# A change to a kernel

A Trainium2 kernel in Tile for eight cores. Each change is traced through the code before it is run; then its result is given, and at the end why.

## The inputs

From the reference program:

~~~python
kernel_name = 'mk_recurrent_d2_jaxref_r8_aeaab0'
~~~

The reference program's inputs, by name, type and shape, before any split over the cores:

~~~text
L0_attn_hidden_states: bfloat16 [2, 512, 256]
L0_attn_Wq: bfloat16 [256, 256]
L0_attn_Wk: bfloat16 [256, 64]
L0_attn_Wv: bfloat16 [256, 64]
L0_attn_Wo: bfloat16 [256, 256]
L0_ffn_w_gate_up: bfloat16 [2048, 256]
L0_ffn_w_down: bfloat16 [256, 1024]
L1_attn_W_in: bfloat16 [768, 256]
L1_attn_b_in: bfloat16 [768]
L1_attn_W_out: bfloat16 [256, 256]
L1_attn_b_out: bfloat16 [256]
L1_ffn_router_w: bfloat16 [256, 8]
L1_ffn_gate_w: bfloat16 [8, 256, 512]
L1_ffn_up_w: bfloat16 [8, 256, 512]
L1_ffn_down_w: bfloat16 [8, 512, 256]
~~~

## The kernel

This version passes the check below.

~~~python
import numpy as np
import ml_dtypes
from concourse import mybir
import concourse.bass as bass
BF = mybir.dt.bfloat16
F32 = mybir.dt.float32
F16 = mybir.dt.float16
U32 = mybir.dt.uint32
ALU = mybir.AluOpType
AX = mybir.AxisListType
ACTF = mybir.ActivationFunctionType
ENG = mybir.EngineType
THETA = 10000.0
def input_shard_spec():
    return {"L0_attn_hidden_states": ("core_a", None, None)}
def _tables():
    f0 = 1.0 / THETA ** (np.arange(0, 8, 2, dtype=np.float32) / 8.0)
    pos = np.arange(512, dtype=np.float32)
    ang = pos[:, None] * np.repeat(f0, 2)[None, :]
    sg8 = np.where(np.arange(8) % 2 == 0, -1.0, 1.0)[None, :]
    cs0 = np.concatenate([np.cos(ang), np.ones((512, 8)), np.sin(ang) * sg8], axis=1).astype(np.float32)
    f1 = 1.0 / THETA ** (np.arange(0, 128, 2, dtype=np.float32) / 128.0)
    a1 = pos[:, None] * np.repeat(f1, 2)[None, :]
    c1, s1 = np.cos(a1), np.sin(a1) * np.where(np.arange(128) % 2 == 0, -1.0, 1.0)[None, :]
    own = np.zeros((8, 128, 4 * 128 + 8), np.float32)
    for r in range(8):
        t = slice((r % 4) * 128, (r % 4) * 128 + 128)
        own[r, :, 0:128] = c1[t].T
        own[r, :, 128:256] = s1[t].T
        own[r, :, 256:384] = c1[t]
        own[r, :, 384:512] = s1[t]
        own[r, :, 512 + (r // 4) * 4: 516 + (r // 4) * 4] = 1.0
    cst = np.zeros((128, 128 + 8), np.float32)
    cst[:, 0:128] = np.eye(128)
    cst[:, 128:136] = np.arange(8)[None, :]
    bf = ml_dtypes.bfloat16
    return cs0, own.reshape(8 * 128, 520).astype(bf), cst.astype(bf)
def kernel(tc, ins, outs):
    nc = tc.nc
    V, A, G, T, S = nc.vector, nc.scalar, nc.gpsimd, nc.tensor, nc.sync
    cs0_np, own_np, cst_np = _tables()
    cs0_d = nc.inline_tensor(cs0_np, name="cs0_tab")
    own_d = nc.inline_tensor(own_np, name="own_tab")
    cst_d = nc.inline_tensor(cst_np, name="cst_tab")
    x = ins["L0_attn_hidden_states"][:, :, :].rearrange("b s d -> (b s) d")
    out = outs[0]
    with tc.sbuf_pool(name="c", bufs=1) as cp, tc.sbuf_pool(name="w", bufs=2) as wp, \
            tc.psum_pool(name="ps", bufs=1) as pp, \
            tc.manual_schedule(engines={ENG.PE, ENG.Activation, ENG.DVE, ENG.Pool, ENG.SP}):
        bank = {"S": 4, "T": 3, "mo": 1}
        def ps(tag, shape, dt=F32):
            return pp.tile(shape, dt, name=tag, tag=tag, bufs=bank[tag])
        xb = cp.tile([128, 4, 256], BF, name="xb")
        S.dma_start(out=xb[:], in_=x.rearrange("(a p) d -> p a d", p=128))
        xT = cp.tile([128, 2, 512], BF, name="xT")
        S.dma_start_transpose(out=xT[:], in_=x)
        wkv = cp.tile([128, 2, 160], BF, name="wkv")
        wq = cp.tile([128, 2, 384], BF, name="wq")
        A.dma_start(out=wkv[:, :, 0:64], in_=ins["L0_attn_Wk"].rearrange("(k p) c -> p k c", p=128))
        A.dma_start(out=wkv[:, :, 96:160], in_=ins["L0_attn_Wv"].rearrange("(k p) c -> p k c", p=128))
        A.dma_start(out=wq[:, :, 0:256], in_=ins["L0_attn_Wq"].rearrange("(k p) c -> p k c", p=128))
        cst = cp.tile([128, 136], BF, name="cst")
        S.dma_start(out=cst[:], in_=cst_d[:, :])
        rpk = cp.tile([128, 4, 24], F32, name="rpk")
        S.dma_start(out=rpk[:], in_=cs0_d[:, :].rearrange("(a p) c -> p a c", p=128))
        wguT = cp.tile([128, 2, 2048], BF, name="wguT")
        wgu = ins["L0_ffn_w_gate_up"]
        for c in range(2):
            for g in (0, 1024):
                S.dma_start_transpose(out=wguT[:, :, g + c * 512:g + c * 512 + 512], in_=wgu[g + c * 512:g + c * 512 + 512, :])
        wdT = cp.tile([128, 8, 256], BF, name="wdT")
        S.dma_start_transpose(out=wdT[:], in_=ins["L0_ffn_w_down"][:, :])
        winT = cp.tile([128, 2, 768], BF, name="winT")
        S.dma_start_transpose(out=winT[:], in_=ins["L1_attn_W_in"][:, :])
        woT = cp.tile([128, 2, 256], BF, name="woT")
        S.dma_start_transpose(out=woT[:], in_=ins["L1_attn_W_out"][:, :])
        wo = cp.tile([128, 2, 256], BF, name="wo")
        S.dma_start(out=wo[:], in_=ins["L0_attn_Wo"].rearrange("(k p) c -> p k c", p=128))
        bpad = cp.tile([1, 1024 + 128], BF, name="bpad")
        S.dma_start(out=bpad[0:1, 0:768], in_=ins["L1_attn_b_in"].rearrange("(o n) -> o n", o=1))
        S.dma_start(out=bpad[0:1, 768:1024], in_=ins["L1_attn_b_out"].rearrange("(o n) -> o n", o=1))
        rw = cp.tile([128, 2, 8], BF, name="rw")
        S.dma_start(out=rw[:], in_=ins["L1_ffn_router_w"].rearrange("(k p) e -> p k e", p=128))
        pids = S.partition_id()
        own = cp.tile([128, 520], BF, name="own")
        S.dma_start(out=own[:], in_=own_d[bass.ds(pids * 128, 128), :])
        gw = [cp.tile([128, 2, 512], BF, name=f"gw{e}") for e in range(8)]
        uw = [cp.tile([128, 2, 512], BF, name=f"uw{e}") for e in range(8)]
        dw = [cp.tile([128, 4, 256], BF, name=f"dw{e}") for e in range(8)]
        for e in range(8):
            S.dma_start(out=gw[e][:], in_=ins["L1_ffn_gate_w"][e].rearrange("(k p) i -> p k i", p=128))
            S.dma_start(out=uw[e][:], in_=ins["L1_ffn_up_w"][e].rearrange("(k p) i -> p k i", p=128))
            S.dma_start(out=dw[e][:], in_=ins["L1_ffn_down_w"][e].rearrange("(k p) i -> p k i", p=128))
        idb = cst[:, 0:128]
        dum = cp.tile([128, 8], F32, name="dum")
        V.memset(dum[:], 0.0)
        meanw = cp.tile([128, 128], BF, name="meanw")
        V.memset(meanw[:], 1.0 / 256)
        zz = cp.tile([128, 512], BF, name="zz")
        V.memset(zz[:], 0.0)
        onesb = cp.tile([1, 128], BF, name="onesb")
        V.memset(onesb[:], 1.0)
        mhalf = cp.tile([128, 4], F32, name="mhalf")
        V.memset(mhalf[:], -0.5)
        kx = cp.tile([128, 16, 64], BF, name="kx")
        V.memset(kx[:], 0.0)
        V.memset(kx[:, :, 48:49], 1.0)
        negm = cp.tile([128, 8, 128], BF, name="negm")
        V.memset(negm[:], 0.0)
        qx = cp.tile([128, 2, 4, 2, 64], BF, name="qx")
        G.memset(qx[:], 0.0)
        ve = cp.tile([128, 4, 4, 33], BF, name="ve")
        G.memset(ve[:], 1.0)
        pidv = V.partition_id()
        own_v = pidv % 4
        A.activation(dum[:, 0:4], dum[:, 4:8], ACTF.Silu)
        def warm(n, tag):
            wt = ps(tag, [128, 512])
            for _ in range(n):
                T.matmul(wt[:], lhsT=meanw[:], rhs=zz[:], start=True, stop=True)
        warm(7, "S")
        pidp = T.partition_id()
        for w, lo, n in ((wkv, 64, 4), (wq, 256, 16)):
            for o in range(2):
                G.tensor_copy(w[:, :, lo + o:lo + n * 8:2].rearrange("p k (h d) -> p k h d", d=4),
                              w[:, :, 0:n * 16].rearrange("p k (h d) -> p k h d", d=16)[:, :, :, 1 - o:8:2])
        ssq = cp.tile([128, 4], F32, name="ssq")
        for i in range(4):
            sqd = wp.tile([128, 256], BF, name=f"sqd{i % 2}")
            if i % 2:
                A.activation(sqd[:], xb[:, i, :], ACTF.Square, scale=1.0 / 16, accum_out=ssq[:, i:i + 1])
            else:
                V.scalar_tensor_tensor(out=sqd[:], in0=xb[:, i, :], scalar=1.0 / 256, in1=xb[:, i, :], op0=ALU.mult, op1=ALU.mult, accum_out=ssq[:, i:i + 1])
        xo = cp.tile([128, 256], BF, name="xo")
        V.tensor_copy(xo[:].unsqueeze(1), xb[:, bass.ds(own_v, 1), :])
        mps = ps("mo", [128, 4])
        for i in range(4):
            for k in range(2):
                T.matmul(mps[:, i:i + 1], lhsT=xT[:, k, i * 128:(i + 1) * 128], rhs=meanw[:, 0:1], start=k == 0, stop=k == 1)
        csk = ps("S", [128, 160])
        for k in range(2):
            T.matmul(csk[:], lhsT=meanw[:], rhs=wkv[:, k, :], start=k == 0, stop=k == 1)
        kvp = [ps("T", [128, 2, 160]) for _ in range(2)]
        for i in range(4):
            for k in range(2):
                T.matmul(kvp[i // 2][:, i % 2, :], lhsT=xT[:, k, i * 128:(i + 1) * 128], rhs=wkv[:, k, :], start=k == 0, stop=k == 1)
        csq = ps("S", [128, 384])
        for k in range(2):
            T.matmul(csq[:], lhsT=meanw[:], rhs=wq[:, k, :], start=k == 0, stop=k == 1)
        qps = ps("S", [128, 384])
        for k in range(2):
            T.matmul(qps[:], lhsT=xT[:, k, bass.ds((pidp % 4) * 128, 128)], rhs=wq[:, k, :], start=k == 0, stop=k == 1)
        warm(5, "S")
        cs = cp.tile([128, 160], F32, name="cs")
        A.activation(cs[:], csk[:], ACTF.Copy, scale=256.0)
        cq = cp.tile([128, 384], F32, name="cq")
        A.activation(cq[:], csq[:], ACTF.Copy, scale=256.0)
        nm = cp.tile([128, 4], F32, name="nm")
        V.tensor_scalar(out=nm[:], in0=mps[:], scalar1=-1.0, scalar2=None, op0=ALU.mult)
        m2 = cp.tile([128, 4], F32, name="m2")
        V.scalar_tensor_tensor(out=m2[:], in0=nm[:], scalar=-1.0, in1=nm[:], op0=ALU.mult, op1=ALU.mult)
        var = cp.tile([128, 4], F32, name="var")
        V.scalar_tensor_tensor(out=var[:], in0=ssq[:], scalar=1e-5, in1=m2[:], op0=ALU.add, op1=ALU.add)
        rs = cp.tile([128, 4], F32, name="rs")
        G.tensor_tensor(out=rs[:], in0=var[:], in1=mhalf[:], op=ALU.pow)
        nmo = cp.tile([128, 1], F32, name="nmo")
        V.tensor_copy(nmo[:], nm[:, bass.ds(own_v, 1)])
        kvu = cp.tile([128, 4, 96], F32, name="kvu")
        for i in range(4):
            V.scalar_tensor_tensor(out=kvu[:, i, :], in0=cs[:, 0:96], scalar=nm[:, i:i + 1], in1=kvp[i // 2][:, i % 2, 0:96], op0=ALU.mult, op1=ALU.add)
        nmr = cp.tile([128, 4], F32, name="nmr")
        V.tensor_tensor(out=nmr[:], in0=nm[:], in1=rs[:], op=ALU.mult)
        own2 = cp.tile([128, 2], F32, name="own2")
        V.tensor_copy(own2[:, 0:1], rs[:, bass.ds(own_v, 1)])
        V.tensor_copy(own2[:, 1:2], nmr[:, bass.ds(own_v, 1)])
        rk = cp.tile([128, 4, 24], F32, name="rk")
        V.tensor_tensor(out=rk[:], in0=rpk[:], in1=rs[:].unsqueeze(2).broadcast_to([128, 4, 24]), op=ALU.mult)
        qu = cp.tile([128, 384], F32, name="qu")
        V.scalar_tensor_tensor(out=qu[:], in0=cq[:], scalar=nmo[:], in1=qps[:], op0=ALU.mult, op1=ALU.add)
        rq = cp.tile([128, 24], F32, name="rq")
        V.tensor_scalar(out=rq[:].unsqueeze(1), in0=rk[:, bass.ds(own_v, 1), :], scalar1=0.25, scalar2=None, op0=ALU.mult)
        xn = cp.tile([128, 256], F32, name="xn")
        xh = cp.tile([128, 2, 256], BF, name="xh")
        A.activation(xn[:], xo[:], ACTF.Identity, scale=own2[:, 0:1], bias=own2[:, 1:2])
        A.copy(xh[:, 0, :], xn[:])
        G.tensor_tensor(out=xh[:, 1, :], in0=xn[:], in1=xh[:, 0, :], op=ALU.subtract)
        vr = cp.tile([128, 4, 64], F32, name="vr")
        for i in range(4):
            A.activation(vr[:, i, :], kvp[i // 2][:, i % 2, 96:160], ACTF.Copy, scale=rs[:, i:i + 1])
        kn = cp.tile([128, 4, 4, 16], F32, name="kn")
        ks = cp.tile([128, 4, 4, 8], F32, name="ks")
        V.tensor_tensor(out=kn[:], in0=kvu[:, :, 0:64].rearrange("p t (v d) -> p t v d", d=16), in1=rk[:, :, 0:16].unsqueeze(2).broadcast_to([128, 4, 4, 16]), op=ALU.mult)
        V.tensor_tensor(out=ks[:], in0=kvu[:, :, 64:96].rearrange("p t (v d) -> p t v d", d=8), in1=rk[:, :, 16:24].unsqueeze(2).broadcast_to([128, 4, 4, 8]), op=ALU.mult)
        qn = cp.tile([128, 16, 16], F32, name="qn")
        qs = cp.tile([128, 16, 8], F32, name="qs")
        V.tensor_tensor(out=qn[:], in0=qu[:, 0:256].rearrange("p (h d) -> p h d", d=16), in1=rq[:, 0:16].unsqueeze(1).broadcast_to([128, 16, 16]), op=ALU.mult)
        V.tensor_tensor(out=kn[:, :, :, 0:8], in0=kn[:, :, :, 0:8], in1=ks[:], op=ALU.add)
        V.tensor_tensor(out=qs[:], in0=qu[:, 256:384].rearrange("p (h d) -> p h d", d=8), in1=rq[:, 16:24].unsqueeze(1).broadcast_to([128, 16, 8]), op=ALU.mult)
        knf = kn[:].rearrange("p t v d -> p (t v) d")
        qxf = qx[:].rearrange("p a j u c -> p (a j) (u c)")
        qv = [qn[:, vp * 8:vp * 8 + 8, :].rearrange("p (u j) d -> p j u d", u=2) for vp in range(2)]
        A.copy(kx[:, :, 0:16], knf)
        G.tensor_copy(kx[:, :, 16:32], kx[:, :, 0:16])
        V.tensor_tensor(out=qn[:, :, 0:8], in0=qn[:, :, 0:8], in1=qs[:], op=ALU.add)
        V.tensor_tensor(out=kx[:, :, 32:48], in0=knf, in1=kx[:, :, 0:16], op=ALU.subtract)
        for vp in range(2):
            A.copy(qx[:, vp, :, :, 0:16], qv[vp])
            G.tensor_copy(qx[:, vp, :, :, 32:48], qx[:, vp, :, :, 0:16])
            V.tensor_tensor(out=qx[:, vp, :, :, 16:32], in0=qv[vp], in1=qx[:, vp, :, :, 0:16], op=ALU.subtract)
        vn = cp.tile([128, 4, 64], F32, name="vn")
        G.tensor_tensor(out=vn[:], in0=cs[:, 96:160].unsqueeze(1).broadcast_to([128, 4, 64]), in1=nmr[:].unsqueeze(2).broadcast_to([128, 4, 64]), op=ALU.mult)
        G.tensor_tensor(out=vn[:], in0=vn[:], in1=vr[:], op=ALU.add)
        vv = vn[:].rearrange("p t (v d) -> p t v d", v=4)
        G.tensor_copy(ve[:, :, :, 0:16], vv)
        G.tensor_tensor(out=ve[:, :, :, 16:32], in0=vv, in1=ve[:, :, :, 0:16], op=ALU.subtract)
        xhT = cp.tile([128, 4, 128], BF, name="xhT")
        h0 = cp.tile([128, 2, 8, 128], BF, name="h0")
        def ffn(c):
            g = ps("T", [128, 4, 128])
            for s in range(4):
                o = (s // 2) * 1024 + (c * 2 + s % 2) * 128
                for u in range(4):
                    T.matmul(g[:, s, :], lhsT=wguT[:, u % 2, o:o + 128], rhs=xhT[:, u, :], start=u == 0, stop=u == 3)
            sg = wp.tile([128, 2, 128], F32, name="sg")
            A.activation(sg[:], g[:, 0:2, :], ACTF.Silu)
            us = wp.tile([128, 2, 128], F32, name="us")
            A.copy(us[:], g[:, 2:4, :])
            hf = wp.tile([128, 2, 128], F32, name="hf")
            G.tensor_tensor(out=hf[:], in0=sg[:], in1=us[:], op=ALU.mult)
            cc = slice(c * 2, c * 2 + 2)
            G.tensor_copy(h0[:, 0, cc, :], hf[:])
            G.tensor_tensor(out=h0[:, 1, cc, :], in0=hf[:], in1=h0[:, 0, cc, :], op=ALU.subtract)
        xhp = ps("mo", [128, 4, 128], BF)
        for u in range(2):
            for k in range(2):
                T.transpose(xhp[:, u * 2 + k, :], xh[:, u, k * 128:(k + 1) * 128], idb)
        A.copy(xhT[:], xhp[:])
        kT = cp.tile([128, 2, 512], BF, name="kT")
        kxf = kx[:].rearrange("p (t v) c -> p t (v c)", v=4)
        qT = cp.tile([128, 8, 128], BF, name="qT")
        q2 = cp.tile([128, 8, 128], BF, name="q2")
        atT = cp.tile([128, 2, 2, 128], BF, name="atT")
        rc = cp.tile([128, 16], F32, name="rc")
        af = cp.tile([128, 16, 16], F32, name="af")
        ah = cp.tile([128, 2, 2, 128], BF, name="ah")
        sS, opsT, pT = {}, {}, {}
        mo = [None]
        def strip(u):
            return slice(64 * u, 64 * u + 64)
        def kqT(vp):
            ktp = ps("S", [128, 512], BF)
            for t in range(4):
                T.transpose(ktp[:, t * 128:(t + 1) * 128], kxf[:, t, vp * 128:(vp + 1) * 128], idb)
            A.copy(kT[:, vp, :], ktp[:])
            qtp = ps("S", [128, 4, 128], BF)
            for j in range(4):
                T.transpose(qtp[:, j, :], qxf[:, vp * 4 + j, :], idb)
            (A.copy if vp else V.tensor_copy)(qT[:, vp * 4:vp * 4 + 4, :], qtp[:])
        def Smm(w):
            if w > 7:
                return
            for u in range(2):
                sS[w, u] = ps("S", [128, 512])
                T.matmul(sS[w, u][:], lhsT=qT[strip(u), w, :], rhs=kT[strip(u), w // 4, :], start=True, stop=True, tile_position=(64 * u, 0))
        def mx(w, u):
            if w > 7:
                return
            V.tensor_reduce(out=negm[:, w, 64 * u + 48:64 * u + 49], in_=sS[w, u][:], axis=AX.X, op=ALU.max, negate=True)
        def aug(w):
            if w > 7:
                return
            if mo[0] is None:
                mo[0] = ps("mo", [128, 512])
            mp = mo[0][:, 384:512]
            T.matmul(mp, lhsT=idb, rhs=qT[:, w, :], start=True, stop=False)
            T.matmul(mp, lhsT=negm[:, w, :], rhs=idb, start=False, stop=True)
            A.copy(q2[:, w, :], mp)
        sT = {}
        def st(w):
            if w > 7:
                return
            sT[w] = [ps("T", [128, 4, 128]) for _ in range(2)]
            for t in range(4):
                for u in range(2):
                    T.matmul(sT[w][u][:, t, :], lhsT=kT[strip(u), w // 4, t * 128:(t + 1) * 128], rhs=q2[strip(u), w, :], start=True, stop=True, tile_position=(64 * u, 0))
        def ex(w, u):
            pT[w, u] = wp.tile([128, 4, 128], F16, name="pT", tag="pT", bufs=6)
            A.activation(pT[w, u][:], sT[w][u][:], ACTF.Exp)
        def pv(w):
            if w < 0:
                return
            vp, j = w // 4, w % 4
            if j == 0:
                opsT[vp] = mo[0][:, 0:264].rearrange("p (h c) -> p h c", c=33)
            for u in range(2):
                for t in range(4):
                    T.matmul(opsT[vp][:, u * 4 + j, :], lhsT=pT[w, u][:, t, :], rhs=ve[:, t, vp * 2 + u, :], start=t == 0, stop=t == 3)
        def norm(vp):
            o = opsT[vp]
            hs = slice(vp * 8, vp * 8 + 8)
            V.reciprocal(rc[:, hs], o[:, :, 32])
            V.tensor_reduce(out=af[:, hs, :], in_=o[:, :, 0:32].rearrange("p h (s d) -> p h d s", s=2), axis=AX.X, op=ALU.add)
            E = V if vp else G
            E.tensor_tensor(out=af[:, hs, :], in0=af[:, hs, :], in1=rc[:, hs].unsqueeze(2).broadcast_to([128, 8, 16]), op=ALU.mult)
            avf = af[:, hs, :].rearrange("p h d -> p (h d)")
            E.tensor_copy(ah[:, vp, 0, :], avf)
            E.tensor_tensor(out=ah[:, vp, 1, :], in0=avf, in1=ah[:, vp, 0, :], op=ALU.subtract)
        def normT(vp):
            tp = ps("S", [128, 2, 128], BF)
            for u in range(2):
                T.transpose(tp[:, u, :], ah[:, vp, u, :], idb)
            (V.tensor_copy if vp else A.copy)(atT[:, vp], tp[:])
        f0 = [None]
        def down(c):
            if c == 0:
                f0[0] = ps("S", [128, 256])
            for b in (c * 2, c * 2 + 1):
                for u in range(2):
                    T.matmul(f0[0][:], lhsT=h0[:, u, b, :], rhs=wdT[:, b, :], start=u + b == 0, stop=u == 1 and b == 7)
        ffn(0)
        kqT(0)
        Smm(0)
        ffn(1)
        kqT(1)
        Smm(1)
        mx(0, 0)
        mx(0, 1)
        ffn(2)
        aug(0)
        mx(1, 0)
        ffn(3)
        A.activation(dum[:, 0:4], dum[:, 4:8], ACTF.Exp)
        Smm(2)
        mx(1, 1)
        st(0)
        aug(1)
        for w in range(8):
            mx(w + 2, 0)
            mx(w + 2, 1)
            ex(w, 0)
            Smm(w + 3)
            st(w + 1)
            ex(w, 1)
            aug(w + 2)
            pv(w)
            if w == 3:
                norm(0)
            if w == 5:
                normT(0)
            if w == 6:
                for c in range(4):
                    down(c)
        A.activation(dum[:, 0:4], dum[:, 4:8], ACTF.Silu)
        norm(1)
        s0 = ps("S", [128, 256])
        for u in range(2):
            T.matmul(s0[:], lhsT=atT[:, 0, u, :], rhs=wo[:, 0, :], start=u == 0, stop=False)
        g0 = cp.tile([128, 256], F32, name="g0")
        A.activation(g0[:], f0[0][:], ACTF.Silu)
        normT(1)
        for u in range(2):
            T.matmul(s0[:], lhsT=atT[:, 1, u, :], rhs=wo[:, 1, :], start=False, stop=u == 1)
        x1 = cp.tile([128, 256], F32, name="x1")
        V.tensor_tensor(out=x1[:], in0=s0[:], in1=g0[:], op=ALU.mult)
        V.tensor_tensor(out=x1[:], in0=x1[:], in1=xo[:], op=ALU.add)
        st1 = cp.tile([128, 6], F32, name="st1")
        mv1 = cp.tile([128, 2], F32, name="mv1")
        rs1 = cp.tile([128, 1], F32, name="rs1")
        V.bn_stats(out=st1[:], in_=x1[:])
        V.bn_aggr(out=mv1[:], in_=st1[:])
        V.tensor_scalar(out=rs1[:], in0=mv1[:, 1:2], scalar1=1e-5, scalar2=None, op0=ALU.add)
        G.tensor_tensor(out=rs1[:], in0=rs1[:], in1=mhalf[:, 0:1], op=ALU.pow)
        xn1 = cp.tile([128, 256], BF, name="xn1")
        V.tensor_scalar(out=xn1[:], in0=x1[:], scalar1=mv1[:, 0:1], scalar2=rs1[:], op0=ALU.subtract, op1=ALU.mult)
        t1 = ps("S", [128, 2, 128], BF)
        for k in range(2):
            T.transpose(t1[:, k, :], xn1[:, k * 128:(k + 1) * 128], idb)
        x1T = cp.tile([128, 2, 128], BF, name="x1T")
        A.copy(x1T[:], t1[:])
        xnf = cp.tile([128, 256], F32, name="xnf")
        V.tensor_scalar(out=xnf[:], in0=x1[:], scalar1=mv1[:, 0:1], scalar2=rs1[:], op0=ALU.subtract, op1=ALU.mult)
        xl1 = cp.tile([128, 256], BF, name="xl1")
        V.tensor_tensor(out=xl1[:], in0=xnf[:], in1=xn1[:], op=ALU.subtract)
        l1T = cp.tile([128, 2, 128], BF, name="l1T")
        acc = cp.tile([128, 256], F32, name="acc")
        mk = cp.tile([128, 8], F32, name="mk")
        gps, ups, hhs = {}, {}, {}
        def GU(e):
            gps[e], ups[e] = ps("S", [128, 4, 128]), ps("T", [128, 4, 128])
            for p, w in ((gps[e], gw[e]), (ups[e], uw[e])):
                for b in range(4):
                    for k in range(2):
                        T.matmul(p[:, b, :], lhsT=w[:, k, b * 128:(b + 1) * 128], rhs=x1T[:, k, :], start=k == 0, stop=k == 1)
            sg = wp.tile([128, 4, 128], BF, name="sg1")
            A.activation(sg[:], gps[e][:], ACTF.Silu)
            hhs[e] = wp.tile([128, 4, 128], BF, name="hh")
            V.tensor_tensor(out=hhs[e][:], in0=ups[e][:], in1=sg[:], op=ALU.mult)
        dop = {}
        def D(e):
            dop[e] = ps("S", [128, 256])
            for b in range(4):
                T.matmul(dop[e][:], lhsT=hhs[e][:, b, :], rhs=dw[e][:, b, :], start=b == 0, stop=b == 3)
        def ACC(e):
            if e == 0:
                V.tensor_scalar(out=acc[:], in0=dop[e][:], scalar1=mk[:, 0:1], scalar2=None, op0=ALU.mult)
            else:
                V.scalar_tensor_tensor(out=acc[:], in0=dop[e][:], scalar=mk[:, e:e + 1], in1=acc[:], op0=ALU.mult, op1=ALU.add)
        GU(0)
        t2 = ps("T", [128, 2, 128], BF)
        for k in range(2):
            T.transpose(t2[:, k, :], xl1[:, k * 128:(k + 1) * 128], idb)
        V.tensor_copy(l1T[:], t2[:])
        kv = ps("mo", [128, 512])
        for k in range(2):
            T.matmul(kv[:], lhsT=x1T[:, k, :], rhs=winT[:, k, 256:768], start=k == 0, stop=False)
        T.matmul(kv[:], lhsT=onesb[:], rhs=bpad[0:1, 256:768], start=False, stop=True)
        lg = ps("T", [128, 8])
        for u, z in enumerate((x1T, l1T)):
            for k in range(2):
                T.matmul(lg[:], lhsT=z[:, k, :], rhs=rw[:, k, :], start=u + k == 0, stop=u + k == 2)
        lgs = cp.tile([128, 8], F32, name="lgs")
        V.tensor_copy(lgs[:], lg[:])
        mxv = cp.tile([128, 8], F32, name="mxv")
        V.max(out=mxv[:], in_=lgs[:])
        mi = cp.tile([128, 8], U32, name="mi")
        V.max_index(out=mi[:], in_max=mxv[:], in_values=lgs[:])
        mif = cp.tile([128, 1], F32, name="mif")
        V.tensor_copy(mif[:], mi[:, 0:1])
        pr = cp.tile([128, 1], F32, name="pr")
        A.activation(pr[:], mxv[:, 0:1], ACTF.Tanh, scale=0.5)
        ksq = cp.tile([128, 256], BF, name="ksq")
        ss = cp.tile([128, 1], F32, name="ss")
        A.activation(ksq[:], kv[:, 0:256], ACTF.Square, accum_out=ss[:])
        vt = cp.tile([128, 256], BF, name="vt")
        A.copy(vt[:], kv[:, 256:512])
        wb = cp.tile([128, 1], BF, name="wb")
        G.tensor_scalar(out=ss[:], in0=ss[:], scalar1=1e-24, scalar2=None, op0=ALU.max)
        G.tensor_tensor(out=wb[:], in0=ss[:], in1=mhalf[:, 0:1], op=ALU.pow)
        GU(1)
        V.tensor_scalar(out=pr[:], in0=pr[:], scalar1=0.5, scalar2=0.5, op0=ALU.mult, op1=ALU.add)
        V.tensor_scalar(out=mk[:], in0=cst[:, 128:136], scalar1=mif[:], scalar2=pr[:], op0=ALU.is_equal, op1=ALU.mult)
        D(0)
        vs = cp.tile([128, 128], BF, name="vs")
        vc = cp.tile([128, 128], BF, name="vc")
        G.tensor_tensor(out=vs[:], in0=vt[:, 0:128], in1=own[:, 384:512], op=ALU.mult)
        G.tensor_tensor(out=vc[:], in0=vt[:, 0:128], in1=own[:, 256:384], op=ALU.mult)
        p1 = cp.tile([128, 256], BF, name="p1")
        p2 = cp.tile([128, 128], BF, name="p2")
        ACC(0)
        V.tensor_tensor(out=p1[:, 128:256], in0=kv[:, 128:256], in1=vt[:, 128:256], op=ALU.mult)
        V.tensor_tensor(out=p2[:, 0:128:2], in0=kv[:, 1:128:2], in1=vs[:, 0:128:2], op=ALU.mult)
        V.tensor_tensor(out=p2[:, 1:128:2], in0=kv[:, 0:128:2], in1=vs[:, 1:128:2], op=ALU.mult)
        V.tensor_tensor(out=p1[:, 0:128], in0=kv[:, 0:128], in1=vc[:], op=ALU.mult)
        GU(2)
        aps = ps("mo", [128, 2])
        T.matmul(aps[:, 0:1], lhsT=p1[:, 0:128], rhs=wb[:], start=True, stop=False)
        T.matmul(aps[:, 0:1], lhsT=p2[:], rhs=wb[:], start=False, stop=True)
        T.matmul(aps[:, 1:2], lhsT=p1[:, 128:256], rhs=wb[:], start=True, stop=True)
        D(1)
        am = cp.tile([128, 2], F32, name="am")
        V.tensor_copy(am[:], aps[:])
        ACC(1)
        aall = cp.tile([128, 8, 2], F32, name="aall")
        with tc.collective(replica_groups=[list(range(8))], shared_outs=[aall[:]], sems=1) as cc:
            (recv,) = cc.sems
            inc = cc.remote_dma_broadcast_einops(aall[:], am[:], remote_sem=recv, repeat="R p f -> S p R f")
            cc.wait_inc(recv, inc, acquire=[aall[:]])
        wqs = cp.tile([128, 2, 128], BF, name="wqs")
        G.tensor_copy(wqs[:, :, 0:128:2], winT[:, :, 1:128:2])
        G.tensor_copy(wqs[:, :, 1:128:2], winT[:, :, 0:128:2])
        G.tensor_copy(bpad[0:1, 1024:1152:2], bpad[0:1, 1:128:2])
        G.tensor_copy(bpad[0:1, 1025:1152:2], bpad[0:1, 0:128:2])
        GU(3)
        D(2)
        ACC(2)
        GU(4)
        D(3)
        ACC(3)
        qq = ps("T", [128, 3, 128])
        for i, (w, b) in enumerate(((lambda k: winT[:, k, 0:128], bpad[0:1, 0:128]), (lambda k: winT[:, k, 128:256], bpad[0:1, 128:256]), (lambda k: wqs[:, k, :], bpad[0:1, 1024:1152]))):
            for k in range(2):
                T.matmul(qq[:, i, :], lhsT=w(k), rhs=x1T[:, k, :], start=k == 0, stop=False)
            T.matmul(qq[:, i, :], lhsT=b, rhs=onesb[:], start=False, stop=True)
        qr = cp.tile([128, 2, 128], BF, name="qr")
        qt = cp.tile([128, 2, 128], BF, name="qt")
        V.tensor_tensor(out=qt[:, 0, :], in0=qq[:, 0, :], in1=own[:, 0:128], op=ALU.mult)
        V.tensor_tensor(out=qt[:, 1, :], in0=qq[:, 2, :], in1=own[:, 128:256], op=ALU.mult)
        A.copy(qr[:, 1, :], qq[:, 1, :])
        V.tensor_tensor(out=qr[:, 0, :], in0=qt[:, 0, :], in1=qt[:, 1, :], op=ALU.add)
        GU(5)
        D(4)
        ACC(4)
        GU(6)
        D(5)
        ACC(5)
        asum = cp.tile([128, 2], F32, name="asum")
        atmp = cp.tile([128, 8, 2], F32, name="atmp")
        V.tensor_tensor(out=atmp[:], in0=aall[:], in1=own[:, 512:520].unsqueeze(2).broadcast_to([128, 8, 2]), op=ALU.mult)
        V.tensor_reduce(out=asum[:], in_=atmp[:].rearrange("p r f -> p f r"), axis=AX.X, op=ALU.add)
        qa = cp.tile([128, 2, 128], BF, name="qa")
        for k in range(2):
            V.tensor_scalar(out=qa[:, k, :], in0=qr[:, k, :], scalar1=asum[:, k:k + 1], scalar2=None, op0=ALU.mult)
        GU(7)
        D(6)
        ACC(6)
        yp = ps("mo", [128, 256])
        T.matmul(yp[:], lhsT=idb, rhs=xn1[:], start=True, stop=False)
        T.matmul(yp[:], lhsT=onesb[:], rhs=bpad[0:1, 768:1024], start=False, stop=False)
        for k in range(2):
            T.matmul(yp[:], lhsT=qa[:, k, :], rhs=woT[:, k, :], start=False, stop=k == 1)
        D(7)
        ACC(7)
        g1 = cp.tile([128, 256], F32, name="g1")
        A.activation(g1[:], acc[:], ACTF.Silu)
        fin = cp.tile([128, 256], F32, name="fin")
        V.tensor_tensor(out=fin[:], in0=yp[:], in1=g1[:], op=ALU.mult)
        res = cp.tile([128, 256], BF, name="res")
        V.tensor_tensor(out=res[:], in0=fin[:], in1=x1[:], op=ALU.add)
        every = cp.tile([128, 8, 256], BF, name="every")
        with tc.collective(replica_groups=[list(range(8))], shared_outs=[every[:]], sems=1) as cc:
            (recv,) = cc.sems
            inc = cc.remote_dma_broadcast_einops(every[:], res[:], remote_sem=recv, repeat="R p f -> S p R f")
            cc.wait_inc(recv, inc, acquire=[every[:]])
        S.dma_start(out=out.rearrange("b s d -> (b s) d").rearrange("(r p) f -> p r f", p=128), in_=every[:])
~~~

## The check

Each version is built for the chip and then run in the instruction-level simulator with its race detector on. The run must end, and the outputs must be finite and agree with the reference within bounds. A version can fail by a data race, a semaphore race, a deadlock, NaN or inf, wrong values, a read of memory that it has not written, or a refusal by the build. The simulator fills memory that was never written with NaN and refuses most reads of bytes that still belong to an earlier tile. Tile gives a tile its slot at its first write; tiles of one tag take their slots in the order in which the code first writes them, while other ready work may be reordered; a deadlock over slots is found when the kernel is built.

## Change 1, to the kernel above

~~~diff
--- before.py
+++ after.py
@@ -50,6 +50,10 @@
         bank = {"S": 4, "T": 3, "mo": 1}
         def ps(tag, shape, dt=F32):
             return pp.tile(shape, dt, name=tag, tag=tag, bufs=bank[tag])
+        pidp = T.partition_id()
+        dum = cp.tile([128, 8], F32, name="dum")
+        V.memset(dum[:], 0.0)
+        A.activation(dum[:, 0:4], dum[:, 4:8], ACTF.Silu)
         xb = cp.tile([128, 4, 256], BF, name="xb")
         S.dma_start(out=xb[:], in_=x.rearrange("(a p) d -> p a d", p=128))
         xT = cp.tile([128, 2, 512], BF, name="xT")
@@ -92,12 +96,10 @@
             S.dma_start(out=uw[e][:], in_=ins["L1_ffn_up_w"][e].rearrange("(k p) i -> p k i", p=128))
             S.dma_start(out=dw[e][:], in_=ins["L1_ffn_down_w"][e].rearrange("(k p) i -> p k i", p=128))
         idb = cst[:, 0:128]
-        dum = cp.tile([128, 8], F32, name="dum")
-        V.memset(dum[:], 0.0)
         meanw = cp.tile([128, 128], BF, name="meanw")
         V.memset(meanw[:], 1.0 / 256)
         zz = cp.tile([128, 512], BF, name="zz")
-        V.memset(zz[:], 0.0)
+        V.memset(zz[:], 1.0)
         onesb = cp.tile([1, 128], BF, name="onesb")
         V.memset(onesb[:], 1.0)
         mhalf = cp.tile([128, 4], F32, name="mhalf")
@@ -113,13 +115,11 @@
         G.memset(ve[:], 1.0)
         pidv = V.partition_id()
         own_v = pidv % 4
-        A.activation(dum[:, 0:4], dum[:, 4:8], ACTF.Silu)
         def warm(n, tag):
             wt = ps(tag, [128, 512])
             for _ in range(n):
                 T.matmul(wt[:], lhsT=meanw[:], rhs=zz[:], start=True, stop=True)
-        warm(7, "S")
-        pidp = T.partition_id()
+        warm(6, "S")
         for w, lo, n in ((wkv, 64, 4), (wq, 256, 16)):
             for o in range(2):
                 G.tensor_copy(w[:, :, lo + o:lo + n * 8:2].rearrange("p k (h d) -> p k h d", d=4),
@@ -140,17 +140,17 @@
         csk = ps("S", [128, 160])
         for k in range(2):
             T.matmul(csk[:], lhsT=meanw[:], rhs=wkv[:, k, :], start=k == 0, stop=k == 1)
+        csq = ps("S", [128, 384])
+        for k in range(2):
+            T.matmul(csq[:], lhsT=meanw[:], rhs=wq[:, k, :], start=k == 0, stop=k == 1)
         kvp = [ps("T", [128, 2, 160]) for _ in range(2)]
         for i in range(4):
             for k in range(2):
                 T.matmul(kvp[i // 2][:, i % 2, :], lhsT=xT[:, k, i * 128:(i + 1) * 128], rhs=wkv[:, k, :], start=k == 0, stop=k == 1)
-        csq = ps("S", [128, 384])
-        for k in range(2):
-            T.matmul(csq[:], lhsT=meanw[:], rhs=wq[:, k, :], start=k == 0, stop=k == 1)
         qps = ps("S", [128, 384])
         for k in range(2):
             T.matmul(qps[:], lhsT=xT[:, k, bass.ds((pidp % 4) * 128, 128)], rhs=wq[:, k, :], start=k == 0, stop=k == 1)
-        warm(5, "S")
+        warm(4, "S")
         cs = cp.tile([128, 160], F32, name="cs")
         A.activation(cs[:], csk[:], ACTF.Copy, scale=256.0)
         cq = cp.tile([128, 384], F32, name="cq")
@@ -181,9 +181,14 @@
         V.tensor_scalar(out=rq[:].unsqueeze(1), in0=rk[:, bass.ds(own_v, 1), :], scalar1=0.25, scalar2=None, op0=ALU.mult)
         xn = cp.tile([128, 256], F32, name="xn")
         xh = cp.tile([128, 2, 256], BF, name="xh")
-        A.activation(xn[:], xo[:], ACTF.Identity, scale=own2[:, 0:1], bias=own2[:, 1:2])
-        A.copy(xh[:, 0, :], xn[:])
+        G.tensor_scalar(out=xn[:], in0=xo[:], scalar1=own2[:, 0:1], scalar2=own2[:, 1:2], op0=ALU.mult, op1=ALU.add)
+        A.activation(xh[:, 0, :], xo[:], ACTF.Identity, scale=own2[:, 0:1], bias=own2[:, 1:2])
         G.tensor_tensor(out=xh[:, 1, :], in0=xn[:], in1=xh[:, 0, :], op=ALU.subtract)
+        xhT = cp.tile([128, 4, 128], BF, name="xhT")
+        xhp = ps("mo", [128, 4, 128], BF)
+        for u in range(2):
+            for k in range(2):
+                T.transpose(xhp[:, u * 2 + k, :], xh[:, u, k * 128:(k + 1) * 128], idb)
         vr = cp.tile([128, 4, 64], F32, name="vr")
         for i in range(4):
             A.activation(vr[:, i, :], kvp[i // 2][:, i % 2, 96:160], ACTF.Copy, scale=rs[:, i:i + 1])
@@ -200,6 +205,7 @@
         qxf = qx[:].rearrange("p a j u c -> p (a j) (u c)")
         qv = [qn[:, vp * 8:vp * 8 + 8, :].rearrange("p (u j) d -> p j u d", u=2) for vp in range(2)]
         A.copy(kx[:, :, 0:16], knf)
+        A.copy(xhT[:], xhp[:])
         G.tensor_copy(kx[:, :, 16:32], kx[:, :, 0:16])
         V.tensor_tensor(out=qn[:, :, 0:8], in0=qn[:, :, 0:8], in1=qs[:], op=ALU.add)
         V.tensor_tensor(out=kx[:, :, 32:48], in0=knf, in1=kx[:, :, 0:16], op=ALU.subtract)
@@ -213,7 +219,6 @@
         vv = vn[:].rearrange("p t (v d) -> p t v d", v=4)
         G.tensor_copy(ve[:, :, :, 0:16], vv)
         G.tensor_tensor(out=ve[:, :, :, 16:32], in0=vv, in1=ve[:, :, :, 0:16], op=ALU.subtract)
-        xhT = cp.tile([128, 4, 128], BF, name="xhT")
         h0 = cp.tile([128, 2, 8, 128], BF, name="h0")
         def ffn(c):
             g = ps("T", [128, 4, 128])
@@ -223,18 +228,16 @@
                     T.matmul(g[:, s, :], lhsT=wguT[:, u % 2, o:o + 128], rhs=xhT[:, u, :], start=u == 0, stop=u == 3)
             sg = wp.tile([128, 2, 128], F32, name="sg")
             A.activation(sg[:], g[:, 0:2, :], ACTF.Silu)
-            us = wp.tile([128, 2, 128], F32, name="us")
-            A.copy(us[:], g[:, 2:4, :])
             hf = wp.tile([128, 2, 128], F32, name="hf")
-            G.tensor_tensor(out=hf[:], in0=sg[:], in1=us[:], op=ALU.mult)
+            if c < 2:
+                us = wp.tile([128, 2, 128], F32, name="us")
+                A.copy(us[:], g[:, 2:4, :])
+                G.tensor_tensor(out=hf[:], in0=sg[:], in1=us[:], op=ALU.mult)
+            else:
+                V.tensor_tensor(out=hf[:], in0=g[:, 2:4, :], in1=sg[:], op=ALU.mult)
             cc = slice(c * 2, c * 2 + 2)
             G.tensor_copy(h0[:, 0, cc, :], hf[:])
             G.tensor_tensor(out=h0[:, 1, cc, :], in0=hf[:], in1=h0[:, 0, cc, :], op=ALU.subtract)
-        xhp = ps("mo", [128, 4, 128], BF)
-        for u in range(2):
-            for k in range(2):
-                T.transpose(xhp[:, u * 2 + k, :], xh[:, u, k * 128:(k + 1) * 128], idb)
-        A.copy(xhT[:], xhp[:])
         kT = cp.tile([128, 2, 512], BF, name="kT")
         kxf = kx[:].rearrange("p (t v) c -> p t (v c)", v=4)
         qT = cp.tile([128, 8, 128], BF, name="qT")
@@ -251,11 +254,11 @@
             ktp = ps("S", [128, 512], BF)
             for t in range(4):
                 T.transpose(ktp[:, t * 128:(t + 1) * 128], kxf[:, t, vp * 128:(vp + 1) * 128], idb)
-            A.copy(kT[:, vp, :], ktp[:])
+            (V.tensor_copy if vp else A.copy)(kT[:, vp, :], ktp[:])
             qtp = ps("S", [128, 4, 128], BF)
             for j in range(4):
                 T.transpose(qtp[:, j, :], qxf[:, vp * 4 + j, :], idb)
-            (A.copy if vp else V.tensor_copy)(qT[:, vp * 4:vp * 4 + 4, :], qtp[:])
+            V.tensor_copy(qT[:, vp * 4:vp * 4 + 4, :], qtp[:])
         def Smm(w):
             if w > 7:
                 return
@@ -321,35 +324,34 @@
         kqT(0)
         Smm(0)
         ffn(1)
-        kqT(1)
         Smm(1)
         mx(0, 0)
         mx(0, 1)
+        aug(0)
+        kqT(1)
+        Smm(2)
         ffn(2)
-        aug(0)
         mx(1, 0)
+        mx(1, 1)
+        st(0)
         ffn(3)
         A.activation(dum[:, 0:4], dum[:, 4:8], ACTF.Exp)
-        Smm(2)
-        mx(1, 1)
-        st(0)
-        aug(1)
         for w in range(8):
             mx(w + 2, 0)
             mx(w + 2, 1)
             ex(w, 0)
+            pv(w - 1)
+            aug(w + 1)
             Smm(w + 3)
             st(w + 1)
             ex(w, 1)
-            aug(w + 2)
-            pv(w)
-            if w == 3:
+            if w == 4:
                 norm(0)
-            if w == 5:
+            if w == 6:
                 normT(0)
-            if w == 6:
                 for c in range(4):
                     down(c)
+        pv(7)
         A.activation(dum[:, 0:4], dum[:, 4:8], ACTF.Silu)
         norm(1)
         s0 = ps("S", [128, 256])
~~~

### Trace

1. Hunks in order.
   - `pidp`, `dum`, its memset and the Silu warm-up move to the top.
   - `zz` becomes 1.0. `warm(7, "S")` becomes `warm(6, "S")`.
   - `csq` goes before `kvp`; the second warm becomes 4 matmuls.
   - `xn` is computed on Pool by `tensor_scalar`, and `xh[:, 0, :]` directly by ACT from `xo`. The `xhp` transposes (tag "mo") move up, with `A.copy(xhT[:], xhp[:])` after the `kx` copy.
   - `ffn(c)` for c >= 2 uses a VectorE multiply that reads PSUM `g`.
   - `kqT`: `kT` for vp=1 and both `qT` copies go to VectorE.
   - The lead-in and head loop are reordered: `aug` by w+1, `pv` by w-1, `norm(0)` at w=4, `normT(0)` at w=6, and a final `pv(7)`.

2. Early moves. `dum[:, 4:8]` is written by `V.memset(dum[:], 0.0)` before the Silu reads it. `pidp` is still defined before `qps` uses it. `zz` is read only by `warm`, whose PSUM tile nobody reads, so 1.0 reaches no output.

3. Does moving `csq` disturb tag "S" (4 banks)? First writes are warm, csk, csq, qps, warm. The order within the tag is unchanged. The fifth needs the first warm bank, which has no reader to wait for. `csq` needs the Pool-made columns of `wq`, and those copies are traced before it.

4. Is the new `xn` legal and right? `G.tensor_scalar(out=xn[:], in0=xo[:], scalar1=own2[:, 0:1], scalar2=own2[:, 1:2], ...)` has SBUF operands only, and both scalars are fp32 [128,1]. `own2` is filled by two VectorE copies before it. ACT computes scale*in+bias with a single rounding (the Trainium skill, "ScalarE: Activation LUTs"), so its bf16 high part may differ by a rounding from that of `xn`. The low part is `xn - xh[:, 0, :]`, so the sum still reconstructs `xn`.

5. `xhp` early: "mo" has one bank, and `mps` is released by the `nm` read. PE order is warm(4), four transposes, ffn(0). `idb` is defined well before. ACT order is cs, cq, xh, four vr, kx, xhT. None of those before xhT needs PE work placed after the transposes. The names `xhT` and `xhp` exist before their first use, and `ffn` still finds `xhT`.

6. `ffn(2)` and `ffn(3)`: `V.tensor_tensor(out=hf[:], in0=g[:, 2:4, :], in1=sg[:], ...)` has one PSUM and one SBUF input. The PSUM page of the Trainium skill allows at most one tensor from PSUM, so this is legal. `hf` and `sg` have two slots each; the third use waits for Pool's reads of ffn(0), which depend on nothing later.

7. Tag "S" through the new lead-in. After warm(4) the live banks are csk, csq, qps, warm.
   - kqT(0): ktp0 and qtp0 take banks freed by the `cs` and `cq` reads.
   - Smm(0): two tiles take the qps and warm banks.
   - Smm(1): two tiles take the ktp0 and qtp0 banks, freed by an ACT copy and a VectorE copy.
   - kqT(1): ktp1 and qtp1 take the banks of sS[0,*], freed by `mx(0, 0)` and `mx(0, 1)`, which are ahead on VectorE.
   - Smm(2): needs two more. The live tiles are sS[1,0], sS[1,1], ktp1, qtp1.

8. Does Smm(2) close a cycle? VectorE order is mx(0,0), mx(0,1), kT1 copy, qT1 copy, hf of ffn(2), mx(1,0), mx(1,1). If Smm(2) had to take the oldest banks (sS[1,*]), it would wait for mx(1,0). That sits behind hf(2), which needs the ffn(2) matmuls, which sit behind Smm(2) on PE: a cycle. But slots come from a free pool at the first write. The two VectorE copies of kqT(1) free ktp1 and qtp1 and need only transposes ahead of Smm(2). Smm(2) can take those two, so the cycle does not arise under free-slot allocation. It remains the tightest point.

9. Tag "T" (3 banks): kvp0, kvp1, g0 fill it. g1 and g2 take kvp banks or g0 after the kvu/vr or ACT reads. st(0) takes two while g2 holds one: g0 and g1 are released by Silu and the `us` copies. ffn(3) then needs g2's bank, released by Silu(2) on ACT and hf(2) on VectorE, both issued earlier. Does ffn(3) wait on ex(0)? No; g2 suffices. In loop w=0, st(1) needs two banks: g3's after hf(3), and one after `ex(0, 0)`. Even oldest-first would need ex(0,1), whose ACT predecessors are ex(0,0) and the q2 copy of aug(1), and aug(1) precedes st(1) on PE. No cycle.

10. Data order in the loop. Before it: Smm 0-2, mx 0-1, aug(0), st(0).
    - w=0: mx(2), ex(0,0), pv(-1) returns, aug(1) reads negm 1 (written), Smm(3), st(1) reads q2[1], ex(0,1).
    - w=4: mx(6), ex(4,0), pv(3), aug(5), Smm(7), st(5), ex(4,1), norm(0).
    - w=7: mx(9) returns, ex(7,0), pv(6), aug(8) and st(8) return, ex(7,1); then pv(7).
    Each w gets one aug, one st, two ex and one pv. kT and qT for vp=1 are needed first by Smm(4) at w=1, after kqT(1).

11. Does the shared "mo" bank lose data? aug writes columns 384:512 and pv writes 0:264 of one tile. `start=True` clears bits over the whole bank but not data (the Trainium skill, "PSUM"). Each aug pair and each four-step pv group runs contiguously on PE, so no open group is interrupted. `opsT[1]` overlays `opsT[0]`: pv(3) is at w=4, norm(0) follows at the end of w=4, and pv(4) comes at w=5. norm's reads therefore precede the overwrite, and Tile tracks that dependency and same-bank pairs of engines.

12. `mo[0]` is created by aug(0), before any pv; its slot needs only `A.copy(xhT[:], xhp[:])`. pT has 6 slots: ex(3,0) reuses ex(0,0)'s, read by pv(0) at w=1. PE's pv(w-1) waits on ex(w-1,1), ahead on ACT of anything that waits for it.

13. Tail: normT(0) at w=6 follows norm(0); its tile and `f0` come after Smm(7) and after mx(7) at w=5, so banks are free. down reads all `h0`, written in the lead-in. norm(1) follows pv(7). The moved `kT` copy reads bf16 PSUM into SBUF, which VectorE may do.

14. Weighing: no certain fault was found. The riskiest new access is Smm(2) taking banks right after kqT(1), closed by `(V.tensor_copy if vp else A.copy)(kT[:, vp, :], ktp[:])` and the `qT` copy, which free two banks ahead of hf(2). The forecast is a pass; should it fail, a slot deadlock there is the likeliest form.

Verdict before the run: it passes the check (chance of passing: 83 in 100).

### Result

The version passed the check.

## Why change 1 passed

A near version deadlocked:

~~~text
concourse.bass_interp.DeadlockException: Deadlock detected!
Tile S_449 (needed by I-450, InstMatmult from kernel.py::256) is waiting for a slot of tag 'S' (without tag= or offset=, a tile's tag is its name) of pool 'ps' (bufs=4); all of that tag's slots are held by S_412, S_414, S_422, S_424.
If the tiles on a line above must be live at the same time, raise bufs= for their tag or give some of them another tag.
Core 0, ins I-451, InstMatmult from kernel.py::256 deadlocked waiting for instruction I-450, InstMatmult from kernel.py::256 to start in instruction I-451
[cut]
~~~

From that version to this one:

~~~diff
--- before.py
+++ after.py
@@ -329,7 +329,7 @@
         mx(0, 1)
         aug(0)
+        kqT(1)
         Smm(2)
         ffn(2)
-        kqT(1)
         mx(1, 0)
         mx(1, 1)
~~~

The narrowest place is tag "S", four banks, in the new lead-in. After `Smm(1)` two banks hold `sS[1,*]`. `kqT(1)` takes the two that `mx(0, 0)` and `mx(0, 1)` free, so all four are held when `Smm(2)` is traced. On VectorE both copies of `kqT(1)` stand ahead of `mx(1, 0)`, and they need only transposes that precede `Smm(2)`. They empty both banks, and `Smm(2)` takes them. The line that keeps it right is `kqT(1)` placed before `Smm(2)`.

The near version has `Smm(2)` first and `kqT(1)` after `ffn(2)`. `Smm(2)` then takes the banks of `sS[0,*]`. The message says S_449 waits for a slot of tag "S" held by S_412, S_414, S_422 and S_424. By the hunk headers, line 256 is the transpose into `ktp`, so S_449 is the `ktp` tile of `kqT(1)`; by the code's order the holders are the four tiles of the tag first written just before it, those of `Smm(1)` and `Smm(2)`. Only `mx(1, 0)` and later reductions free those, and on VectorE they stand behind `(V.tensor_copy if vp else A.copy)(kT[:, vp, :], ktp[:])`, which needs that very tile.

The rule is that a tile's slot comes free only after its last read or write, and that, where `tc.manual_schedule` orders the engine, a reader behind a waiter on one queue cannot run. It follows from the code's order and the message. Nothing here was run on a chip.

The trace in hindsight. The forecast was right. Step 8 decided it: the two VectorE copies of `kqT(1)` free `ktp1` and `qtp1` ahead of `Smm(2)`, with step 7 counting the four banks. Step 8 rested on a condition, "under free-slot allocation"; the pass settles that no slot cycle forms in this order. The near run shows how narrow it was: the cycle closes once `kqT(1)` comes after `Smm(2)`, and the trace placed the risk at that same pair.

To carry over. When a change reorders the first writes of tiles that share one PSUM tag, list the holders of its banks at each first write, and check that the reader freeing the needed bank is not queued behind an instruction that needs the waiting tile.
